# A change to a kernel

A Trainium2 kernel in Tile for eight cores. Each change is traced through the code before it is run; then its result is given, and at the end why.

## The inputs

From the reference program:

~~~python
kernel_name = 'mk_adj_resnorm_d2_adj_r2_90cfc2'
~~~

The reference program's inputs, by name, type and shape, before any split over the cores:

~~~text
x: bfloat16 [4096, 128]
adj: bfloat16 [4096, 4096]
L0_gnn_x2: bfloat16 [4096, 128]
L0_gnn_eps1: bfloat16 [1]
L0_gnn_eps2: bfloat16 [1]
L0_gnn_W1: bfloat16 [3, 128, 128]
L0_gnn_b1: bfloat16 [3, 128]
L0_gnn_W2: bfloat16 [3, 128, 128]
L0_gnn_b2: bfloat16 [3, 128]
L0_gnn_Wm: bfloat16 [128, 256]
L0_gnn_bm: bfloat16 [128]
L1_gnn_gcn_w: bfloat16 [128, 128]
L1_gnn_gcn_b: bfloat16 [128]
L1_gnn_ln_g: bfloat16 [128]
L1_gnn_ln_b: bfloat16 [128]
L1_gnn_w_in: bfloat16 [128, 512]
L1_gnn_conv_w: bfloat16 [256, 4]
L1_gnn_conv_b: bfloat16 [256]
L1_gnn_w_xp: bfloat16 [256, 40]
L1_gnn_w_dt: bfloat16 [8, 256]
L1_gnn_b_dt: bfloat16 [256]
L1_gnn_A_log: bfloat16 [256, 16]
L1_gnn_D_skip: bfloat16 [256]
L1_gnn_w_out: bfloat16 [256, 128]
~~~

## The kernel

This version passes the check below.

~~~python
from contextlib import ExitStack
import concourse.bass as bass
from concourse import mybir
from concourse.libnrt import ArmIdentity
from concourse.masks import make_identity
from concourse.replica_groups import get_dma_mask_from_physical
BF = mybir.dt.bfloat16
F32 = mybir.dt.float32
AF = mybir.ActivationFunctionType
ALU = mybir.AluOpType
GROUP = [list(range(8))]
N = 4096
KB = 32
NS = 2
W = 259
OD, EV = 2, 131
EPS = 1e-5
ARMS = {}
for _k in range(512):
    _a = ArmIdentity(_k, n=512)
    ARMS[(_a.node_id_4, _a.logical)] = _a.pa
def to_first(arm):
    rank = arm.logical % 8
    cores = [ARMS[(arm.node_id_4, arm.logical - rank + r)] for r in range(8)]
    return rank, cores[0], [get_dma_mask_from_physical(c.phys, cores[0].phys) for c in cores]
def input_shard_spec():
    return {}
def kernel(tc, ins, outs):
    nc = tc.nc
    out = outs[0]
    pid_s = nc.sync.partition_id()
    pid_v = nc.vector.partition_id()
    ET = mybir.EngineType
    with (
        tc.tile_pool(name="cst", bufs=1) as cst,
        tc.tile_pool(name="big", bufs=1) as big,
        tc.tile_pool(name="wk", bufs=2) as wk,
        tc.tile_pool(name="ps", bufs=1, space=bass.MemoryType.PSUM) as ps,
        ExitStack() as late,
        tc.manual_schedule(engines={ET.PE, ET.Activation, ET.DVE, ET.Pool, ET.SP}),
    ):
        early = ExitStack()
        st1 = early.enter_context(tc.tile_pool(name="st1", bufs=1))
        ps1 = early.enter_context(tc.tile_pool(name="ps1", bufs=1, space=bass.MemoryType.PSUM))
        def mm(o, l, r, st=True, sp=True):
            nc.tensor.matmul(o, l, r, start=st, stop=sp)
        nc.scalar.preload_act_table_set("natural_log_exp_and_others")
        adj = ins["adj"]
        adj_v = adj[:, :].rearrange("(b p two) k -> b two p k", p=128, two=2)
        adj_n = [st1.tile([128, N], BF, name="adjn", bufs=4) for _ in range(2 * NS)]
        def load_adj(i, pieces, which=None):
            w = N // pieces
            for c in which or range(pieces):
                nc.sync.dma_start(
                    out=adj_n[i][:, c * w:(c + 1) * w],
                    in_=adj_v[bass.ds(pid_s + (i // 2) * 8, 1), i % 2, :, c * w:(c + 1) * w].rearrange("u p k -> (u p) k"),
                )
        xk = st1.tile([128, 16, 2, 128], BF, name="xk")
        x2k = st1.tile([128, 16, 2, 128], BF, name="x2k")
        halo = st1.tile([6, N], BF, name="halo")
        def load_x(t, name):
            v = ins[name][:, :].rearrange("(b p two) f -> p b two f", p=128, two=2)
            for c in range(4):
                nc.sync.dma_start(out=t[:, 4 * c:4 * c + 4], in_=v[:, 4 * c:4 * c + 4])
        load_adj(0, 4)
        wrap = nc.sync.snap((pid_s * 256 + (N - 3)) % N)
        nc.sync.dma_start(out=halo[0:3, :], in_=adj[bass.ds(wrap, 3), :])
        nc.sync.dma_start(out=halo[3:6, :], in_=adj[bass.ds(pid_s * 256 + 2045, 3), :])
        load_x(xk, "x")
        load_adj(1, 4)
        load_x(x2k, "L0_gnn_x2")
        load_adj(2, 4, (0, 1))
        w_nat = cst.tile([128, 8, 128], BF, name="w_nat")
        for t, name in enumerate(("L0_gnn_W1", "L0_gnn_W2")):
            nc.sync.dma_start(out=w_nat[:, 3 * t:3 * t + 3, :], in_=ins[name][:, :, :].rearrange("l o f -> o l f"))
        nc.sync.dma_start(out=w_nat[:, 6:8, :], in_=ins["L0_gnn_Wm"][:, :].rearrange("o (t f) -> o t f", t=2))
        load_adj(2, 4, (2, 3))
        load_adj(3, 2)
        ident = cst.tile([128, 128], BF, name="ident")
        make_identity(nc, ident[:])
        gd = nc.gpsimd.dma_start
        bcol_b = cst.tile([128, 9], BF, name="bcol_b")
        for t, name in enumerate(("L0_gnn_eps1", "L0_gnn_eps2")):
            gd(out=bcol_b[:, 6 + t:7 + t], in_=ins[name][:].rearrange("(u o) -> u o", u=1).to_broadcast([128, 1]))
        for t, name in enumerate(("L0_gnn_b1", "L0_gnn_b2")):
            gd(out=bcol_b[:, 3 * t:3 * t + 3], in_=ins[name][:, :].rearrange("l o -> o l"))
        bm_b = cst.tile([128, 128], BF, name="bm_b")
        gd(out=bm_b[:], in_=ins["L0_gnn_bm"][:].rearrange("(u o) -> u o", u=1).to_broadcast([128, 128]))
        gd(out=bcol_b[:, 8:9], in_=ins["L1_gnn_gcn_b"][:].rearrange("(p o) -> p o", o=1))
        OFF_CB, OFF_DT = 0, 256
        brow = cst.tile([128, 512], BF, name="brow")
        nc.vector.memset(brow[:], 0.0)
        junk0 = ps.tile([128, 512], F32, name="junk0", tag="c", bufs=2)
        for _ in range(8):
            mm(junk0[:], brow[:, 0:128], brow[:])
        w_xp = cst.tile([128, 2, 40], BF, name="w_xp")
        gd(out=w_xp[:], in_=ins["L1_gnn_w_xp"][:, :].rearrange("(a p) k -> p a k", p=128))
        w_in = cst.tile([128, 512], BF, name="w_in")
        gd(out=w_in[:], in_=ins["L1_gnn_w_in"][:, :])
        cw_b = cst.tile([128, 2, 4], BF, name="cw_b")
        w_dt = cst.tile([8, 256], BF, name="w_dt")
        alog_b = cst.tile([128, 4], BF, name="alog_b")
        gcn_w = cst.tile([128, 128], BF, name="gcn_w")
        lng_b = cst.tile([128, 2], BF, name="lng_b")
        dsk_b = cst.tile([128, 2], BF, name="dsk_b")
        w_out = cst.tile([128, 2, 128], BF, name="w_out")
        nc.sync.dma_start(out=cw_b[:], in_=ins["L1_gnn_conv_w"][:, :].rearrange("(a p) k -> p a k", p=128))
        nc.sync.dma_start(out=w_dt[:], in_=ins["L1_gnn_w_dt"][:, :])
        alog_v = ins["L1_gnn_A_log"][:, :].rearrange("(a c h d) n -> c (d n) a h", a=2, c=8, h=2)
        for a in range(2):
            nc.sync.dma_start(out=alog_b[:, 2 * a:2 * a + 2], in_=alog_v[bass.ds(pid_s, 1), :, a, :].rearrange("u p h -> (u p) h"))
        for o, name in ((OFF_CB, "L1_gnn_conv_b"), (OFF_DT, "L1_gnn_b_dt")):
            nc.sync.dma_start(out=brow[0:1, o:o + 256], in_=ins[name][:].rearrange("(u o) -> u o", u=1))
        nc.sync.dma_start(out=gcn_w[:], in_=ins["L1_gnn_gcn_w"][:, :])
        for t, name in enumerate(("L1_gnn_ln_g", "L1_gnn_ln_b")):
            nc.sync.dma_start(out=lng_b[:, t:t + 1], in_=ins[name][:].rearrange("(p o) -> p o", o=1))
        nc.sync.dma_start(out=dsk_b[:], in_=ins["L1_gnn_D_skip"][:].rearrange("(a p) -> p a", p=128))
        nc.sync.dma_start(out=w_out[:], in_=ins["L1_gnn_w_out"][:, :].rearrange("(a p) o -> p a o", p=128))
        ones = cst.tile([128, 256], BF, name="ones")
        nc.vector.memset(ones[:], 1.0)
        mean_m = cst.tile([128, 128], BF, name="mean_m")
        nc.vector.memset(mean_m[:], 1.0 / 128)
        eighth = cst.tile([128, 128], BF, name="eighth")
        nc.vector.memset(eighth[:], 0.125)
        c40 = cst.tile([128, 1], F32, name="c40")
        nc.vector.memset(c40[:], 40.0)
        hmask = cst.tile([128, 8], F32, name="hmask")
        nc.vector.memset(hmask[:], 1.0)
        nc.vector.memset(hmask[:, 0:1], 0.0)
        SW = 4 + NS * 1024
        states = [cst.tile([128, SW], BF, name=f"state{q}") for q in range(4)]
        for q in range(4):
            nc.gpsimd.memset(states[q][:], 0.0)
        CW, BW = 516, 4098
        cb = cst.tile([128, 6 * CW + NS * BW], BF, name="cb")
        BO = [2 * CW, 4 * CW + BW]
        SL = [0, CW, 2 * CW + BW, 3 * CW + BW, 4 * CW + 2 * BW, 5 * CW + 2 * BW]
        CO = [[SL[i] for i in o] for o in ((1, 0, 2, 3), (4, 5, 3, 2))]
        bs = [cb[:, o:o + 2048].rearrange("p (r e m) -> p r e m", r=8, e=2) for o in BO]
        cs = [cb[:, o + 2048:o + 4096].rearrange("p (e r m) -> p e r m", e=2, r=8) for o in BO]
        for o in SL:
            nc.vector.memset(cb[:, o:o + 1], 0.0)
            nc.vector.memset(cb[:, o + 513:o + 514], 0.0)
        for j in range(NS):
            nc.vector.memset(cb[:, BO[j] + 4096:BO[j] + BW], 0.0)
        xs_dt = [cst.tile([128, 8, 128], BF, name=f"xsdt{j}") for j in range(NS)]
        for t in xs_dt:
            nc.vector.memset(t[64:128].rearrange("p r m -> p (r m)"), 0.0)
        xs_du = [cst.tile([32, 8, 256], BF, name=f"xsdu{j}") for j in range(NS)]
        hm = cst.tile([128, 1], F32, name="hm")
        cen_m = cst.tile([128, 128], BF, name="cen_m")
        w_t = cst.tile([128, 8, 128], BF, name="w_t")
        bcol = cst.tile([128, 9], F32, name="bcol")
        xb = cst.tile([128, NS, 2, 128], BF, name="xb")
        def setup_l0():
            nc.vector.tensor_copy(hm[:], hmask[:, bass.ds(pid_v, 1)])
            nc.vector.tensor_tensor(cen_m[:], ident[:], mean_m[:], ALU.subtract)
            pt = ps.tile([128, 8, 128], BF, name="pt", tag="c", bufs=2)
            for i in range(8):
                nc.tensor.transpose(pt[:, i, :], w_nat[:, i, :], ident[:])
            nc.scalar.copy(w_t[:], pt[:])
        def setup_cols():
            nc.vector.tensor_copy(bcol[:], bcol_b[:])
            nc.vector.tensor_scalar(bcol[:, 6:8], bcol[:, 6:8], 2.0, None, ALU.add)
        def setup_res():
            for j in range(NS):
                nc.vector.tensor_tensor(
                    xb[:, j], xk[:, bass.ds(pid_v + 8 * j, 1)].rearrange("p u two f -> p (u two) f"),
                    bm_b[:].unsqueeze(1).to_broadcast([128, 2, 128]), ALU.add)
        e0 = cst.tile([128, 4, 128], BF, name="e0")
        e1 = cst.tile([128, 4, 128], BF, name="e1")
        es = cst.tile([128, 4, 128], BF, name="es")
        sel8 = cst.tile([8, 128], BF, name="sel8")
        rsel = cst.tile([128, 2, 4, 128], BF, name="rsel")
        a_sc = cst.tile([128, 4], F32, name="a_sc")
        mrow = cst.tile([128, W], BF, name="mrow")
        nc.vector.memset(mrow[:], 0.0)
        lnb_m = cst.tile([128, W], BF, name="lnb_m")
        lng = cst.tile([128, 2], F32, name="lng")
        dsk = cst.tile([128, 2], F32, name="dsk")
        cw = cst.tile([128, 2, 4], F32, name="cw")
        diag = cst.tile([128, 4, 2, 128], BF, name="diag")
        w_k = cst.tile([128, 4, 2, 128], BF, name="w_k")
        xdt_t = cst.tile([8, 2, 128], BF, name="xdt_t")
        w_c = cst.tile([128, 2, 256], BF, name="w_c")
        w_bc = cst.tile([128, 2, 2, 128], BF, name="w_bc")
        def setup_bc():
            for t in range(2):
                for a in range(2):
                    nc.gpsimd.tensor_copy(
                        w_bc[:, a, t, :].rearrange("p (d n) -> p d n", n=16),
                        w_xp[:, a, 8 + 16 * t:24 + 16 * t].unsqueeze(1).to_broadcast([128, 8, 16]),
                    )
        def setup_sel():
            for t, e in ((0, e0), (1, e1)):
                nc.gpsimd.tensor_copy(
                    e[:].rearrange("p (a h) (d n) -> p a (h d) n", a=2, n=16),
                    ident[:, 0:64].rearrange("p (a e c) -> p e a c", a=2, e=2)[:, t].unsqueeze(3).to_broadcast([128, 2, 16, 16]),
                )
            nc.gpsimd.tensor_add(es[:], e0[:], e1[:])
            nc.gpsimd.tensor_copy(
                sel8[:].rearrange("p (d n) -> p d n", n=16), ident[0:8, 0:8].unsqueeze(2).to_broadcast([8, 8, 16]))
        def setup_diag():
            nc.gpsimd.tensor_copy(cw[:], cw_b[:])
            for k in range(4):
                for a in range(2):
                    nc.gpsimd.tensor_scalar(diag[:, k, a, :], ident[:], cw[:, a, k:k + 1], 0.0, ALU.mult, ALU.add)
        def setup_wk(k):
            pk = ps.tile([128, 2, 128], F32, name="pk", tag="c", bufs=2)
            for a in range(2):
                mm(pk[:, a, :], ones[:, 0:128], diag[:, k, a, :])
            nc.vector.tensor_tensor(w_k[:, k, :, :], pk[:], w_in[:, 0:256].rearrange("p (a c) -> p a c", a=2), ALU.mult)
        def setup_wc1():
            pt = ps.tile([8, 2, 128], BF, name="pt8", tag="c", bufs=2)
            for a in range(2):
                nc.tensor.transpose(pt[:, a, :], w_xp[:, a, 0:8], ident[:])
            nc.vector.tensor_copy(xdt_t[:], pt[:])
        def setup_wc2():
            pk = ps.tile([128, 2, 256], F32, name="pk2", tag="t", bufs=2)
            for a in range(2):
                mm(pk[:, a, :], xdt_t[:, a, :], w_dt[:])
            nc.vector.tensor_copy(w_c[:], pk[:])
        def setup_rsel(t):
            pt = ps.tile([128, 4, 128], BF, name="pt", tag="t", bufs=2)
            for q in range(4):
                nc.tensor.transpose(pt[:, q, :], (e0, e1)[t][:, q, :], ident[:])
            nc.vector.tensor_copy(rsel[:, t, :, :], pt[:])
        cen_g = cst.tile([128, 128], BF, name="cen_g")
        dg = wk.tile([128, 128], BF, name="dg", bufs=1)
        def setup_cen():
            pg = ps.tile([128, 128], F32, name="pg", tag="t", bufs=2)
            mm(pg[:], cen_m[:], dg[:])
            nc.vector.tensor_copy(cen_g[:], pg[:])
        w_outc = cst.tile([128, 2, 128], BF, name="w_outc")
        def setup_out():
            for a in range(2):
                st = wk.tile([128, 6], F32, name="st")
                nc.vector.bn_stats(st[:], w_out[:, a, :])
                mv = wk.tile([128, 1, 2], F32, name="mv")
                nc.vector.bn_aggr(mv[:, 0, :], st[:])
                nc.vector.tensor_scalar(w_outc[:, a, :], w_out[:, a, :], mv[:, 0, 0:1], None, ALU.subtract)
        def setup_a():
            nc.scalar.activation(a_sc[:], alog_b[:], AF.Exp)
            nc.vector.tensor_scalar(a_sc[:], a_sc[:], -1.0, None, ALU.mult)
            nc.vector.tensor_copy(lng[:], lng_b[:])
            nc.vector.tensor_copy(dsk[:], dsk_b[:])
            nc.vector.tensor_scalar(dg[:], ident[:], lng[:, 0:1], None, ALU.mult)
            for c0, c1 in ((0, OD), (EV - 1, EV)):
                nc.vector.tensor_scalar(mrow[0:1, c0:c1], hm[0:1, :].to_broadcast([1, c1 - c0]), 1e30, -1e30, ALU.mult, ALU.add)
            nc.vector.tensor_copy(lnb_m[:], lng_b[:, 1:2].to_broadcast([128, W]))
            nc.vector.tensor_scalar(lnb_m[:, 0:OD], lnb_m[:, 0:OD], hm[:], None, ALU.mult)
            nc.vector.tensor_scalar(lnb_m[:, EV - 1:EV], lnb_m[:, EV - 1:EV], hm[:], None, ALU.mult)
        adj_t = big.tile([128, KB, NS * W], BF, name="adj_t")
        x_new = cst.tile([128, NS, 2, 128], BF, name="x_new")
        x_all = big.tile([128, 16, 2, 128], BF, name="x_all")
        g_ps = [ps.tile([128, W], F32, name=f"g{j}", tag=f"g{j}") for j in range(NS)]
        axs = [ps1.tile([128, 2, 128], F32, name="ax", tag="ax", bufs=2) for i in range(4)]
        def layer_norm(srcs, dsts, on_act=0):
            n = len(srcs)
            mv = wk.tile([128, n, 2], F32, name="mv")
            for i, src in enumerate(srcs):
                st = wk.tile([128, 6], F32, name="st")
                nc.vector.bn_stats(st[:], src)
                nc.vector.bn_aggr(mv[:, i, :], st[:])
            yield
            lv = wk.tile([128, n, 1], F32, name="lv")
            nc.scalar.activation(lv[:], mv[:, :, 1:2], AF.Ln, bias=EPS)
            nc.scalar.activation(lv[:], lv[:], AF.Exp, scale=-0.5)
            yield
            for i in range(n - on_act, n):
                nb = wk.tile([128, 1], F32, name="nb")
                nc.vector.scalar_tensor_tensor(nb[:], mv[:, i, 0:1], -1.0, lv[:, i, :], ALU.mult, ALU.mult)
                nc.scalar.activation(dsts[i], srcs[i], AF.Identity, bias=nb[:], scale=lv[:, i, :])
            for i in range(n - on_act):
                nc.vector.tensor_scalar(dsts[i], srcs[i], mv[:, i, 0:1], lv[:, i, :], ALU.subtract, ALU.mult)
        def l1_products(i, j, r0=0, r1=8):
            for r in range(r0, r1):
                b, two = (i // 2) * 8 + r, i % 2
                mm(g_ps[j][:], x_all[:, b, two, :], adj_t[:, 2 * b + two, j * W:(j + 1) * W], i == 0 and r == 0, i == 3 and r == 7)
        def tcol(i):
            return (i // 2) * W + (EV, OD)[i % 2]
        def tr(i, b):
            pt = ps.tile([128, 8, 128], BF, name="pt", tag="t", bufs=2)
            for k in range(8):
                kb = b * 8 + k
                src = adj_n[i][:, (kb // 2) * 256:(kb // 2 + 1) * 256].rearrange("p (m two) -> p two m", two=2)[:, kb % 2, :]
                nc.tensor.transpose(pt[:, k, :], src, ident[:])
            dst = adj_t[:, b * 8:(b + 1) * 8, tcol(i):tcol(i) + 128]
            if b % 2 and i < 2:
                nc.scalar.copy(dst, pt[:])
            else:
                nc.vector.tensor_copy(dst, pt[:])
        def prod(i, g):
            t = g // 4
            for kb in range((g % 4) * 8, (g % 4) * 8 + 8):
                mm(axs[i][:, t, :], (xk, x2k)[t][:, kb // 2, kb % 2, :], adj_t[:, kb, tcol(i):tcol(i) + 128], kb == 0, kb == KB - 1)
        def l0_chain(i):
            j, two = i // 2, i % 2
            h2 = wk.tile([128, 2, 128], BF, name="h2")
            nc.vector.tensor_tensor(h2[:], axs[i][:], bcol[:, 6:8].unsqueeze(2).to_broadcast([128, 2, 128]), ALU.mult)
            hs = [h2[:, 0, :], h2[:, 1, :]]
            yield
            for l in range(3):
                for t in range(2):
                    pl = ps.tile([128, 128], F32, name="pl", tag="t" if i == 3 else "c", bufs=2)
                    mm(pl[:], w_t[:, 3 * t + l, :], hs[t])
                    h = wk.tile([128, 128], BF, name=f"h{t}", bufs=3)
                    if t == 0 or i < 3:
                        nc.scalar.activation(h[:], pl[:], AF.Relu, bias=bcol[:, 3 * t + l:3 * t + l + 1])
                    else:
                        nc.vector.tensor_scalar(h[:], pl[:], bcol[:, 3 * t + l:3 * t + l + 1], 0.0, ALU.add, ALU.max)
                    hs[t] = h[:]
                yield
            pl = ps.tile([128, 128], F32, name="pl", tag="t" if i == 3 else "c", bufs=2)
            mm(pl[:], ident[:], xb[:, j, two, :], True, False)
            for t in range(2):
                mm(pl[:], hs[t], w_t[:, 6 + t, :], False, t == 1)
            yield from layer_norm([pl[:]], [x_new[:, j, two, :]])
            dst = x_all[:, j * 8:(j + 1) * 8, two, :]
            with tc.collective(replica_groups=GROUP, shared_outs=[dst], sems=1) as cc:
                (sem,) = cc.sems
                inc = cc.remote_dma_broadcast_einops(dst, x_new[:, j, two, :], remote_sem=sem, repeat="R p f -> S p R f")
                cc.wait_inc(sem, inc, acquire=[dst])
            yield
        def halo_tr(pt, k0, k1):
            for kb in range(k0, k1):
                src = halo[:, (kb // 2) * 256:(kb // 2 + 1) * 256].rearrange("p (m two) -> p two m", two=2)[:, kb % 2, :]
                nc.tensor.transpose(pt[:, kb, :], src, ident[0:6, 0:6])
        def halo_cols(pt):
            for j in range(NS):
                nc.vector.tensor_copy(adj_t[:, :, j * W:j * W + 1], pt[:, :, 3 * j:3 * j + 1])
                nc.vector.tensor_copy(adj_t[:, :, j * W + 1:j * W + 2], pt[:, :, 3 * j + 2:3 * j + 3])
                nc.vector.tensor_copy(adj_t[:, :, j * W + EV - 1:j * W + EV], pt[:, :, 3 * j + 1:3 * j + 2])
        setup_sel()
        setup_bc()
        setup_diag()
        for b in range(4):
            tr(0, b)
        pth = ps.tile([128, KB, 6], BF, name="pth", tag="c", bufs=2)
        for g in range(4):
            halo_tr(pth, 8 * g, 8 * g + 8)
            prod(0, g)
        tr(1, 0)
        halo_cols(pth)
        tr(1, 1)
        prod(1, 0)
        tr(1, 2)
        prod(1, 1)
        tr(1, 3)
        prod(1, 2)
        prod(0, 4)
        prod(1, 3)
        for g in range(5, 8):
            prod(0, g)
        setup_cols()
        c0, c1, c2, c3 = (l0_chain(i) for i in range(4))
        next(c0)
        tr(2, 0)
        prod(1, 4)
        tr(2, 1)
        prod(1, 5)
        setup_l0()
        prod(1, 6)
        tr(2, 2)
        prod(1, 7)
        next(c0)
        next(c1)
        tr(2, 3)
        setup_res()
        prod(2, 0)
        next(c0)
        prod(2, 1)
        tr(3, 0)
        next(c0)
        prod(2, 2)
        tr(3, 1)
        next(c0)
        prod(2, 3)
        prod(2, 4)
        next(c0)
        prod(2, 5)
        next(c0)
        next(c1)
        tr(3, 2)
        prod(2, 6)
        next(c1)
        tr(3, 3)
        prod(2, 7)
        next(c2)
        next(c1)
        prod(3, 0)
        next(c1)
        prod(3, 1)
        next(c1)
        prod(3, 2)
        prod(3, 3)
        next(c1)
        next(c2)
        prod(3, 4)
        next(c2)
        prod(3, 5)
        next(c2)
        prod(3, 6)
        next(c2)
        prod(3, 7)
        next(c2)
        next(c3)
        next(c2)
        l1_products(0, 0, 0, 4)
        next(c3)
        l1_products(0, 0, 4, 8)
        next(c3)
        l1_products(0, 1, 0, 4)
        next(c3)
        l1_products(0, 1, 4, 8)
        next(c3)
        setup_wk(0)
        setup_wk(1)
        l1_products(1, 0, 0, 2)
        next(c3)
        l1_products(1, 0, 2, 8)
        next(c3)
        setup_wk(2)
        setup_wk(3)
        l1_products(2, 0, 0, 4)
        setup_wc1()
        l1_products(2, 0, 4, 8)
        setup_a()
        setup_wc2()
        l1_products(3, 0)
        early.close()
        sc = late.enter_context(tc.tile_pool(name="sc", bufs=2, reuse_waits="tile"))
        ps2 = late.enter_context(tc.tile_pool(name="ps2", bufs=1, space=bass.MemoryType.PSUM, reuse_waits="tile"))
        zg = cst.tile([128, NS, 2, 2, 128], BF, name="zg")
        skip = cst.tile([128, NS, 2, 2, 128], BF, name="skip")
        kept = {}
        def chain(j):
            def pst(shape, name, tag=None):
                return ps.tile(shape, F32, name=name, tag=tag or ("c", "t")[j], bufs=2)
            gt = wk.tile([128, W], BF, name="gt")
            nc.scalar.copy(gt[:], g_ps[j][:])
            yield
            ph = pst([128, W], "ph")
            if j == 0:
                mm(ph[:], ones[:, 0:128], mrow[:], True, False)
            mm(ph[:], gcn_w[:], gt[:], j == 1, True)
            hr = wk.tile([128, W], BF, name="hr")
            if j == 0:
                nc.scalar.activation(hr[:], ph[:], AF.Relu, bias=bcol[:, 8:9])
            else:
                nc.vector.tensor_scalar(hr[:], ph[:], bcol[:, 8:9], 0.0, ALU.add, ALU.max)
            yield
            pc = pst([128, W], "pc")
            mm(pc[:], cen_m[:], hr[:])
            sq = wk.tile([128, W], BF, name="sq")
            if j == 0:
                nc.scalar.activation(sq[:], pc[:], AF.Square)
                pc = pst([128, W], "pcg")
                mm(pc[:], cen_g[:], hr[:])
            else:
                pcs = wk.tile([128, W], BF, name="pcs", bufs=1)
                nc.vector.tensor_copy(pcs[:], pc[:])
                yield
                nc.vector.tensor_tensor(sq[:], pcs[:], pcs[:], ALU.mult)
                pc = pcs
            yield
            pv = pst([128, W], "pv")
            mm(pv[:], mean_m[:], sq[:])
            rs = wk.tile([128, W], F32, name="rsw")
            nc.scalar.activation(rs[:], pv[:], AF.Ln, bias=EPS)
            nc.scalar.activation(rs[:], rs[:], AF.Exp, scale=-0.5)
            yield
            hn = wk.tile([128, W], BF, name="hn")
            nc.vector.tensor_tensor(hn[:], pc[:], rs[:], ALU.mult)
            h = wk.tile([128, W], BF, name="hln")
            if j == 0:
                nc.vector.tensor_tensor(h[:], hn[:], lnb_m[:], ALU.add)
            else:
                nc.vector.tensor_scalar(h[:], hn[:], lng[:, 0:1], lng[:, 1:2], ALU.mult, ALU.add)
            yield
            taps = ((OD - 2, EV - 1, OD - 1, EV), (EV - 1, OD - 1, EV, OD))
            ev = wk.tile([128, 2, 256], F32, name="ev")
            u = wk.tile([128, 2, 2, 128], BF, name="u")
            uf = u[:].rearrange("p a e m -> p a (e m)")
            pxs = []
            for a in range(2):
                px = pst([128, 2, 128], "px")
                pxf = px[:].rearrange("p e m -> p (e m)")
                mm(pxf, brow[:, OFF_CB + a * 128:OFF_CB + (a + 1) * 128], ones[:, 0:256], True, False)
                for e in range(2):
                    for k in range(4):
                        mm(px[:, e, :], w_k[:, k, a, :], h[:, taps[e][k]:taps[e][k] + 128], False, e == 1 and k == 3)
                if j == 0:
                    nc.vector.tensor_scalar(ev[:, a, :], pxf, -40.0, None, ALU.max)
                pxs.append(pxf)
            yield
            def cap(a):
                if j:
                    nc.scalar.activation(ev[:, a, :], pxs[a], AF.Relu, bias=40.0)
            def exp1(a):
                nc.scalar.activation(ev[:, a, :], ev[:, a, :], AF.Exp, scale=-1.0, bias=40.0 if j else 0.0)
            def ln1(a):
                nc.scalar.activation(ev[:, a, :], ev[:, a, :], AF.Ln, bias=1.0)
            def sigm(a):
                nc.scalar.activation(ev[:, a, :], ev[:, a, :], AF.Exp, scale=-1.0)
            for f, a in (((cap, 0), (exp1, 0), (cap, 1), (ln1, 0), (exp1, 1), (sigm, 0), (ln1, 1), (sigm, 1)) if j else
                         ((exp1, 0), (ln1, 0), (exp1, 1), (sigm, 0), (ln1, 1), (sigm, 1))):
                f(a)
            for a in range(2):
                nc.vector.tensor_tensor(uf[:, a, :], pxs[a], ev[:, a, :], ALU.mult)
                if j == a:
                    pd = pst([128, 2, 256], "pd", "c")
                    for o in range(2):
                        mm(pd[:, o, :], brow[:, OFF_DT + o * 128:OFF_DT + (o + 1) * 128], ones[:, 0:256], o == 0, False)
                    if j == 0:
                        for o in range(2):
                            mm(pd[:, o, :], w_c[:, 0, o * 128:(o + 1) * 128], uf[:, 0, :], False, False)
                if j == 0 or a == 0:
                    yield
            yield
            for o, a in ((0, 1), (1, 1)) if j == 0 else ((0, 0), (1, 0), (0, 1), (1, 1)):
                mm(pd[:, o, :], w_c[:, a, o * 128:(o + 1) * 128], uf[:, a, :], False, a == 1 and o == 1)
            if j == 1:
                yield
            pbc = pst([128, 2, 256], "pbc", "c")
            for t in range(2):
                for a in range(2):
                    mm(pbc[:, t, :], w_bc[:, a, t, :], uf[:, a, :], a == 0, a == 1)
            bcb = wk.tile([128, 4, 128], BF, name="bcb")
            if j == 0:
                for t in range(2):
                    nc.vector.tensor_copy(bcb[:, 2 * t:2 * t + 2], pbc[:, t].rearrange("p (e m) -> p e m", e=2))
            yield
            av = wk.tile([128, 2, 256], F32, name="av")
            sdt = wk.tile([128, 2, 2, 128], BF, name="sdt")
            sdu = wk.tile([128, 2, 2, 128], BF, name="sdu")
            parts = [slice(0, 2)] if j else [slice(0, 1), slice(1, 2)]
            for p in parts:
                nc.scalar.activation(av[:, p], pd[:, p], AF.Abs)
            for p in parts:
                nc.scalar.activation(av[:, p], av[:, p], AF.Exp, scale=-1.0)
            if j:
                yield
            for p in parts:
                nc.scalar.activation(av[:, p], av[:, p], AF.Ln, bias=1.0)
            yield
            if j:
                nc.scalar.copy(bcb[:], pbc[:].rearrange("p t (e m) -> p (t e) m", e=2))
                yield
            for p in parts:
                nc.vector.scalar_tensor_tensor(sdt[:, p].rearrange("p a e m -> p a (e m)"), pd[:, p], 0.0, av[:, p], ALU.max, ALU.add)
            yield
            for p in parts:
                nc.vector.tensor_tensor(sdu[:, p], sdt[:, p], u[:, p], ALU.mult)
            kept[j] = (h, u, bcb, sdu, sdt)
            yield
        def exchange(j):
            dt_d, du_d = xs_dt[j][0:64, :, :], xs_du[j][:]
            b_d, c_d = bs[j], cs[j]
            with tc.collective(replica_groups=GROUP, shared_outs=[dt_d, du_d, b_d, c_d], sems=4) as cc:
                s0, s1, s2, s3 = cc.sems
                yield
                h, u, bcb, sdu, sdt = kept[j]
                def send_b():
                    return cc.remote_dma_broadcast_einops(b_d, bcb[:, 0:2, :], remote_sem=s2, repeat="R p g m -> S p R g m")
                def send_t():
                    return cc.remote_dma_broadcast_einops(
                        dt_d, sdt[:].rearrange("p a e m -> p (a e) m"), remote_sem=s0,
                        rearrange="R (S c) g m -> S (g c) R m", sizes=dict(S=8))
                def send_u():
                    return cc.remote_dma_broadcast_einops(
                        du_d, sdu[:].rearrange("p a e m -> p a (e m)"), remote_sem=s1,
                        rearrange="R (S c) a f -> S (a c) R f", sizes=dict(S=8))
                if j == 0:
                    inc_b, inc_t, inc_u = send_b(), send_t(), send_u()
                else:
                    inc_u, inc_t, inc_b = send_u(), send_t(), send_b()
                inc_c = cc.remote_dma_broadcast_einops(c_d, bcb[:, 2:4, :], remote_sem=s3, repeat="R p g m -> S p g R m")
                cc.wait_inc(s0, inc_t, acquire=[dt_d])
                cc.wait_inc(s1, inc_u, acquire=[du_d])
                cc.wait_inc(s2, inc_b, acquire=[b_d])
                cc.wait_inc(s3, inc_c, acquire=[c_d])
            yield
        skz = cst.tile([128, 2, 2, 128], BF, name="skz")
        gates = {}
        def gate_cb(j):
            pr = wk.tile([128, 128], BF, name="pr", bufs=1)
            bcb = kept[j][2]
            nc.gpsimd.tensor_tensor(pr[:], bcb[:, 0, :], bcb[:, 2, :], ALU.mult)
            yield
            pcb = ps.tile([128, 128], F32, name="pcb", tag="c", bufs=2)
            mm(pcb[:], eighth[:], pr[:])
            cbs = wk.tile([128, 128], F32, name=f"cbs{j}", bufs=1)
            if j:
                nc.scalar.copy(cbs[:], pcb[:])
            else:
                nc.vector.tensor_copy(cbs[:], pcb[:])
            gates["cb", j] = cbs
        def gate_tcb(j):
            tcb = wk.tile([128, 2, 128], BF, name="tcb", bufs=1)
            nc.gpsimd.tensor_tensor(
                tcb[:], kept[j][3][:, :, 0, :], gates["cb", j][:].unsqueeze(1).to_broadcast([128, 2, 128]), ALU.mult)
            gates["tcb", j] = tcb
        def gate_z(j):
            h, u, bcb, sdu, sdt = kept[j]
            pz = ps.tile([128, 2, 2, 128], F32, name="pz", tag="c", bufs=2)
            for a in range(2):
                for e in range(2):
                    mm(pz[:, a, e, :], w_in[:, 256 + a * 128:384 + a * 128], h[:, (EV, OD)[e]:(EV, OD)[e] + 128])
            pzf = pz[:].rearrange("p a e m -> p a (e m)")
            nc.scalar.copy(zg[:, j].rearrange("p a e m -> p a (e m)"), pzf)
            yield
            ez = wk.tile([128, 2, 256], F32, name="ez", tag="av")
            nc.scalar.activation(ez[:], pzf, AF.Relu, bias=40.0)
            yield
            nc.scalar.activation(ez[:], ez[:], AF.Exp, scale=-1.0, bias=40.0)
            yield
            nc.scalar.activation(ez[:], ez[:], AF.Ln, bias=1.0)
            yield
            sg = wk.tile([128, 2, 256], BF, name=f"sg{j}", bufs=1)
            nc.scalar.activation(sg[:], ez[:], AF.Exp, scale=-1.0)
            gates[j] = sg
            yield
        def gate_u(j):
            u = kept[j][1]
            for a in range(2):
                if j:
                    nc.scalar.mul(skip[:, j, a], u[:, a], dsk[:, a:a + 1])
                else:
                    nc.vector.tensor_scalar(skip[:, j, a], u[:, a], dsk[:, a:a + 1], None, ALU.mult)
        def gate_skip(j):
            (nc.vector if j else nc.gpsimd).tensor_tensor(
                skip[:, j, :, 0, :], skip[:, j, :, 0, :], gates["tcb", j][:], ALU.add)
        def gate_mul(eng, z, sg):
            eng.tensor_tensor(z, z, sg, ALU.mult)
        def by_row(j):
            return gates[j][:].rearrange("p a (e m) -> p a e m", e=2)
        def gate_skz():
            for e in range(2):
                nc.vector.tensor_tensor(skz[:, :, e, :], skip[:, 1, :, e, :], zg[:, 1, :, e, :], ALU.mult)
        steps = [(j, hf, q) for j in range(NS) for hf in range(2) for q in range(4)]
        NST = len(steps)
        live = {}
        def s_dma(s, n):
            j, hf, q = steps[s]
            r0 = 4 * hf
            ur = sc.tile([128, 2, 1024], BF, name="ur", bufs=2)
            for k in range(n):
                nc.sync.dma_start(
                    out=ur[:, k],
                    in_=xs_du[j][8 * (q + k):8 * (q + k) + 8, r0:r0 + 4, :].rearrange("p r f -> p (r f)").unsqueeze(1).to_broadcast([8, 16, 1024]))
                live[s + k] = dict(ur=ur)
        def s_exp(s, between=None):
            j, hf, q = steps[s]
            d = live[s]
            xf = xs_dt[j][:, 4 * hf:4 * hf + 4, :].rearrange("p r m -> p (r m)")
            pa = ps2.tile([128, 2, 512], F32, name="pa")
            mm(pa[:, 0, :], e0[:, q, :], xf)
            mm(pa[:, 1, :], e1[:, q, :], xf)
            if between:
                between()
            psm = ps.tile([128, 512], F32, name="psm", tag="g0")
            mm(psm[:], es[:, q, :], xf)
            d["a01"] = sc.tile([128, 2, 512], BF, name="a01", bufs=3)
            nc.scalar.activation(d["a01"][:], pa[:], AF.Exp, scale=a_sc[:, q:q + 1])
            d["ap"] = sc.tile([128, 512], F32, name="ap", bufs=3)
            nc.scalar.activation(d["ap"][:], psm[:], AF.Exp, scale=a_sc[:, q:q + 1])
        def s_bb(s, n=1):
            j, hf, q = steps[s]
            bbs = sc.tile([128, 2, 4, 2, 128], BF, name="bb", bufs=2)
            for k in range(n):
                live[s + k]["bb"] = bbs[:, k]
            b = bs[j][:, 4 * hf:4 * hf + 4]
            if s == 0:
                for e in range(2):
                    nc.vector.tensor_tensor(bbs[:, 0, :, e, :], live[0]["sel"][e], b[:, :, e, :], ALU.mult)
            else:
                nc.vector.tensor_tensor(
                    bbs[:, 0:n].rearrange("p k r e m -> p k (r e m)"), live[s]["ur"][:, 0:n],
                    b.rearrange("p r e m -> p (r e m)").unsqueeze(1).to_broadcast([128, n, 1024]), ALU.mult)
        def s_sel():
            live[0]["sel"] = []
            for e in range(2):
                o = ps.tile([128, 4, 128], F32, name="sel", tag="c", bufs=2)
                mm(o[:], sel8[:], xs_du[0][0:8, 0:4, e * 128:(e + 1) * 128])
                live[0]["sel"].append(o[:])
        def s_w(s):
            j, hf, q = steps[s]
            d = live[s]
            d["w"] = sc.tile([128, 512], BF, name="w", bufs=3)
            (nc.vector if s == 0 else nc.gpsimd).tensor_tensor(
                d["w"][:].rearrange("p (r m) -> p r m", r=4), d["bb"][:, :, 0, :],
                d["a01"][:, 1, :].rearrange("p (r m) -> p r m", r=4), ALU.mult)
        def s_cas(s):
            j, hf, q = steps[s]
            d = live[s]
            nc.gpsimd.tensor_tensor(
                cb[:, CO[j][q] + 1:CO[j][q] + 513], cs[j][:, 0, 4 * hf:4 * hf + 4, :].rearrange("p r m -> p (r m)"), d["a01"][:, 0, :], ALU.mult)
        def s_beta(s):
            d = live[s]
            d["pb"] = ps.tile([128, 512], F32, name="pb", tag="t", bufs=2)
            mm(d["pb"][:].rearrange("p (r m) -> p r m", r=4), ident[:], d["bb"][:, :, 1, :], True, False)
            mm(d["pb"][:], ident[:], d["w"][:], False, True)
        def s_scan(s):
            j, hf, q = steps[s]
            d = live[s]
            st = states[q]
            o = (2 * j + hf) * 512
            init = 0.0 if o == 0 else st[:, o + 1:o + 2]
            nc.vector.tensor_tensor_scan(st[:, o + 2:o + 514], d["ap"][:], d["pb"][:], init, ALU.mult, ALU.add)
        def s_y(s):
            j, hf, q = steps[s]
            d = live[s]
            st = states[q]
            o = (2 * j + hf) * 512
            d["y"] = sc.tile([128, 2, 514], BF, name="y")
            c_lo, c_hi = CO[j][q], BO[j] + 3072 + 512 * hf
            if s == NST - 2:
                nc.gpsimd.tensor_tensor(d["y"][:, 1, 0:256], cb[:, c_hi:c_hi + 256], st[:, o + 2:o + 258], ALU.mult)
                nc.vector.tensor_tensor(d["y"][:, 0, 0:514], cb[:, c_lo:c_lo + 514], st[:, o:o + 514], ALU.mult)
                nc.vector.tensor_tensor(d["y"][:, 1, 256:512], cb[:, c_hi + 256:c_hi + 512], st[:, o + 258:o + 514], ALU.mult)
                return
            for m0, m1 in ((0, 514),) if s < NST - 1 else ((0, 258), (258, 514)):
                ca = cb[:, c_lo + m0:c_lo + m1]
                sa = st[:, o + m0:o + m1]
                c = bass.AP(ca.tensor, ca.offset, [list(ca.ap[0]), [c_hi - c_lo, 2], [1, m1 - m0]])
                sv = bass.AP(sa.tensor, sa.offset, [list(sa.ap[0]), [2, 2], [1, m1 - m0]])
                nc.vector.tensor_tensor(d["y"][:, :, m0:m1], c, sv, ALU.mult)
        ys = {}
        def s_out(s, half=None):
            j, hf, q = steps[s]
            d = live[s]
            split = s >= NST - 4
            for h in range(2 if split else 1):
                if half not in (None, h):
                    continue
                if q == 0:
                    live["yp", h] = ps.tile([128, 512], F32, name="yp", tag=f"g{1 - h}")
                yp = live["yp", h]
                y = d["y"]
                m0, m1 = (256 * h, 256 * h + 256) if split else (0, 512)
                if s == NST - 2:
                    if h == 0:
                        for e, g in ((0, 0), (0, 1), (1, 1), (1, 0)):
                            mm(live["yp", g][:, 0:256], rsel[:, e, q, :], y[:, e, 256 * g + 1 - e:256 * g + 257 - e], False, False)
                    continue
                mm(yp[:, 0:m1 - m0], rsel[:, 1, q, :], y[:, 1, m0:m1], q == 0, False)
                mm(yp[:, 0:m1 - m0], rsel[:, 0, q, :], y[:, 0, m0 + 1:m1 + 1], False, q == 3)
                if q == 3:
                    if hf == 0:
                        ys[j] = sc.tile([64, 8, 128], BF, name="ys")
                    yd = ys[j][:, 4 * hf + m0 // 128:4 * hf + m1 // 128, :].rearrange("p r m -> p (r m)")
                    nc.scalar.copy(yd, yp[0:64, 0:m1 - m0])
        yrs, pos = {}, {}
        fas = [sc.tile([128, 8, 256], BF, name=f"fa{j}", bufs=1) for j in range(NS)]
        odd = sc.tile([128, NS, 128], BF, name="odd", bufs=1)
        def y_bcast(j, cc, sem):
            yr = yrs[j]
            inc = cc.remote_dma_broadcast_einops(
                yr[:], ys[j][:], remote_sem=sem, rearrange="R (g c) S m -> S (R c) g m", sizes=dict(g=4))
            cc.wait_inc(sem, inc, acquire=[yr[:]])
        def send_y(j):
            yrs[j] = sc.tile([128, 4, 128], BF, name="yr")
            with tc.collective(replica_groups=GROUP, shared_outs=[yrs[j][:]], sems=1) as cc:
                yield
                y_bcast(j, cc, cc.sems[0])
            yield
        def finale():
            yrs[1] = sc.tile([128, 4, 128], BF, name="yr")
            outs_ = [yrs[1][:]] + [t[:, 1:8, 0:128] for t in fas] + [t[:, :, 128:256] for t in fas]
            with tc.collective(replica_groups=GROUP, shared_outs=outs_, sems=2 * NS + 3) as cc:
                yield
                y_bcast(1, cc, cc.sems[2 * NS + 2])
                out_early(0)
                out_y(0)
                gate_skip(1)
                gate_mul(nc.vector, zg[:, 1, :, 1, :], by_row(1)[:, :, 1, :])
                gate_skz()
                out_early(1)
                out_y(1)
                out_norm(0)
                out_send(0, cc)
                out_store(0, cc)
                out_norm(1)
                out_send(1, cc)
                out_store(1, cc)
                out_done(cc)
                cc.wait_inc(
                    cc.sems[2 * NS + 1], NS * nc.gpsimd.remote_dma_broadcast_local_sem_inc,
                    acquire_for_writing=[odd[:]], block_collective=True)
            yield
        def out_early(j):
            pos[j] = [ps.tile([128, 128], F32, name=f"po{e}", tag="tc"[j], bufs=2)[:] for e in range(2)]
            for e in range(2):
                out_part(j, e)
        def out_part(j, e):
            mm(pos[j][e], ident[:], x_new[:, j, e, :], True, False)
            for a in range(2 if j else 0):
                mm(pos[j][e], skz[:, a, e, :], w_outc[:, a, :], False, False)
        def out_y(j):
            ygs = [sc.tile([128, 2, 128], BF, name=f"yg{e}") for e in range(2)]
            yr = yrs[j][:].rearrange("p (a e) m -> p a e m", e=2)
            if j == 0:
                for e in range(2):
                    nc.vector.tensor_tensor(ygs[e][:], yr[:, :, e, :], skip[:, j, :, e, :], ALU.add)
                gate_mul(nc.vector, zg[:, 0, :, 1, :], by_row(0)[:, :, 1, :])
            for e in range(2):
                nc.vector.tensor_tensor(ygs[e][:], ygs[e][:] if j == 0 else yr[:, :, e, :], zg[:, j, :, e, :], ALU.mult)
            for e in range(2):
                for a in range(2):
                    mm(pos[j][e], ygs[e][:, a, :], w_outc[:, a, :], False, a == 1)
        def out_norm(j):
            dsts = [fas[j][:, 0, 0:128], odd[:, j, :]]
            var = wk.tile([128, 2], F32, name="var")
            for e in range(2):
                nc.scalar.activation(dsts[e], pos[j][e], AF.Square, scale=128.0 ** -0.5, accum_out=var[:, e:e + 1])
            rstd = wk.tile([128, 2], F32, name="rstd")
            nc.scalar.activation(rstd[:], var[:], AF.Ln, bias=EPS)
            nc.scalar.activation(rstd[:], rstd[:], AF.Exp, scale=-0.5)
            nc.scalar.mul(dsts[0], pos[j][0], rstd[:, 0:1])
            nc.vector.tensor_scalar(dsts[1], pos[j][1], rstd[:, 1:2], None, ALU.mult)
        def out_send(j, cc):
            fa, sem = fas[j], cc.sems[j]
            for arm in tc.SwitchCoreId([ET.Pool]):
                rank, first, masks = to_first(arm)
                if rank:
                    cc.remote_dma(
                        fa[:, rank, 0:128], fa[:, 0, 0:128], remote_sem=sem,
                        pid=first.pnc, routing_id=first.rid, dma_engine_mask=masks[rank], local_sem=cc.sems[NS])
            inc = cc.remote_dma_broadcast_einops(
                fa[:, :, 128:256], odd[:, j, :], remote_sem=cc.sems[NS + 1 + j], repeat="R p f -> S p R f",
                local_sem=cc.sems[2 * NS + 1])
            cc.wait_inc(cc.sems[NS + 1 + j], inc, acquire=[fa[:, :, 128:256]])
        def out_store(j, cc):
            fa, sem = fas[j], cc.sems[j]
            for arm in tc.SwitchCoreId([ET.Pool, ET.SP]):
                rank, first, masks = to_first(arm)
                if rank == 0:
                    cc.wait_inc(sem, sum(m.bit_count() for m in masks[1:]), acquire=[fa[:, 1:8, 0:128]])
                    nc.sync.dma_start(
                        out=out[j * 2048:(j + 1) * 2048, :].rearrange("(r p two) f -> p r (two f)", p=128, two=2), in_=fa[:])
        def out_done(cc):
            for arm in tc.SwitchCoreId([ET.Pool]):
                rank, first, masks = to_first(arm)
                if rank:
                    cc.wait_inc(
                        cc.sems[NS], NS * masks[rank].bit_count(),
                        acquire_for_writing=[t[:, 0, 0:128] for t in fas], block_collective=True)
        c0, c1 = chain(0), chain(1)
        junk = ps2.tile([128, 2, 512], F32, name="junk", tag="pa")
        junks = [junk[:, 0, :]]
        def warm(n=1):
            for _ in range(n):
                mm(junks[-1], ident[:], adj_t[:, 0, 0:512])
        next(c0)
        setup_cen()
        l1_products(1, 1, 0, 2)
        next(c0)
        setup_out()
        l1_products(1, 1, 2, 7)
        next(c0)
        l1_products(1, 1, 7, 8)
        l1_products(2, 1, 0, 3)
        next(c0)
        l1_products(2, 1, 3, 8)
        l1_products(3, 1)
        next(c1)
        next(c0)
        next(c0)
        next(c1)
        setup_rsel(0)
        next(c1)
        warm(1)
        next(c0)
        next(c1)
        next(c0)
        setup_rsel(1)
        next(c1)
        next(c0)
        next(c0)
        next(c1)
        next(c0)
        next(c1)
        next(c0)
        next(c0)
        x0 = exchange(0)
        next(x0)
        next(x0)
        next(x0, None)
        cb0 = gate_cb(0)
        next(cb0)
        warm(3)
        next(cb0, None)
        gate_u(0)
        gate_tcb(0)
        gate_skip(0)
        next(c1)
        def bg_gen():
            yield from gate_z(0)
            next(cb1, None)
            yield from gate_z(1)
        bg = bg_gen()
        cb1 = gate_cb(1)
        junks.append(ps.tile([128, 512], F32, name="junk2", tag="g1")[:])
        s_dma(1, 1)
        s_dma(2, 2)
        live[0] = {}
        s_exp(0, s_sel)
        warm(2)
        s_exp(1)
        s_bb(0)
        s_w(0)
        s_cas(0)
        s_beta(0)
        next(c1)
        next(c1)
        s_bb(1)
        LAST = NST - 1
        for s in range(LAST):
            if s % 2 == 0 and s + 4 < NST:
                s_dma(s + 4, 2)
            if s == 1:
                next(c1)
            if s == 2:
                s_out(0)
                s_out(1)
            if s + 2 < NST:
                s_exp(s + 2)
            if s == 1:
                next(c1)
            if s == LAST - 2:
                s_out(s - 2)
            if 3 <= s <= 7 or (s > 8 and s % 4):
                next(bg, None)
            if s > 2 and s % 2 == 0:
                s_out(s - 2 if s < LAST - 1 else s - 1)
            if s == LAST - 3:
                s_bb(s + 2, 2)
            s_scan(s)
            if s == 2:
                next(c1)
            if s % 2 == 0 and s + 2 < LAST - 1:
                s_bb(s + 2, 2)
            if s == 2:
                next(c1)
            if s == LAST - 1:
                s_cas(LAST)
                s_scan(LAST)
                s_y(s)
            elif s % 2:
                s_y(s - 1)
                s_y(s)
            if s < LAST - 2:
                s_w(s + 1)
                s_cas(s + 1)
                s_beta(s + 1)
                if 2 < s < LAST - 3 and s % 2 == 0:
                    s_out(s - 1)
            elif s == LAST - 2:
                s_w(s + 1)
                s_beta(s + 1)
                s_w(LAST)
                s_cas(s + 1)
                junks.append(ps2.tile([128, 2, 512], F32, name="junk3", tag="pa")[:, 0, :])
                s_beta(LAST)
                s_out(s - 1)
            else:
                for _ in bg:
                    pass
                gate_u(1)
                gate_tcb(1)
                gate_mul(nc.gpsimd, zg[:, 1, :, 0, :], by_row(1)[:, :, 0, :])
                warm(4)
                s_out(s)
                s_y(LAST)
                s_out(LAST)
            if s == 0:
                next(c1)
                next(c1)
                x1 = exchange(1)
                next(x1)
            if s == 2:
                next(x1)
                next(x1, None)
            if s == 6:
                next(cb1)
            if s in (7, 12):
                open_y = finale() if s > 8 else send_y(0)
                next(open_y)
            if s == 8:
                gate_mul(nc.gpsimd, zg[:, 0, :, 0, :], by_row(0)[:, :, 0, :])
            if s == 9:
                next(open_y)
                next(open_y, None)
        next(open_y)
        next(open_y, None)
~~~

## The check

Each version is built for the chip and then run in the instruction-level simulator with its race detector on. The run must end, and the outputs must be finite and agree with the reference within bounds. A version can fail by a data race, a semaphore race, a deadlock, NaN or inf, wrong values, a read of memory that it has not written, or a refusal by the build. The simulator fills memory that was never written with NaN and refuses most reads of bytes that still belong to an earlier tile. Tile gives a tile its slot at its first write; tiles of one tag take their slots in the order in which the code first writes them, while other ready work may be reordered; a deadlock over slots is found when the kernel is built.

## Change 1, to the kernel above

~~~diff
--- before.py
+++ after.py
@@ -874,7 +874,6 @@
         next(c0)
         next(c1)
         next(c0)
-        setup_rsel(1)
         next(c1)
         next(c0)
         next(c0)
@@ -889,7 +888,8 @@
         next(x0, None)
         cb0 = gate_cb(0)
         next(cb0)
-        warm(3)
+        setup_rsel(1)
+        warm(1)
         next(cb0, None)
         gate_u(0)
         gate_tcb(0)
~~~

### Trace

1. Diff, in order.
 - Hunk 1 removes `setup_rsel(1)` from between two `next(c0)`/`next(c1)` calls. It touches one `ps` tile `pt`, tag "t" (bufs=2), four PE transposes of `e1`, and a VectorE copy into `rsel[:, 1]`.
 - Hunk 2 puts that call after the first `next(cb0)` and cuts `warm(3)` to `warm(1)`. It touches tag "t" at a later position and the `junk` tile of `ps2`, tag "pa".

2. `warm(1)`. It issues `mm(junks[-1], ident[:], adj_t[:, 0, 0:512])`, and `junks` holds only `junk[:, 0, :]` there. Two fewer matmuls write a tile that nothing reads. Dropping them removes no wait another consumer needs: `pcb` is ordered by `pr` from Pool. Closed.

3. Data of `rsel[:, 1]`. Does any read come before the new write? `rsel` is read only in `s_out`, first called at s == 2 of the loop, after both positions. `e1` is written in `setup_sel`, early. The transposes take BF inputs to a BF `pt` of [128, 4, 128], 1 KiB, one bank; VectorE reads it from PSUM, which is legal. Closed by `if s == 2: s_out(0)`.

4. Which tiles of tag "t" surround the new position? `chain(1)` takes `("c", "t")[j]`, so its default tag is "t". Its resumes, counted by yields with j = 1:
 - 1: `gt`.
 - 2: `ph`.
 - 3: `pc`, copied to `pcs`.
 - 4: `sq`.
 - 5: `pv`.
 - 6: `hn`, `h`.
 - 7: `px` for a = 0 and `px` for a = 1, then yield.
 - 8: `cap`, `exp1`, ..., then `nc.vector.tensor_tensor(uf[:, 0, :], pxs[0], ev[:, 0, :], ALU.mult)`, yield.
 - 9: the same multiply for a = 1, and `pd` with tag "c".

5. Calls of `next(c1)` before `exchange(0)`: after `l1_products(3, 1)` (1), after two `next(c0)` (2), after `setup_rsel(0)` (3), after `warm(1)` and a `next(c0)` (4), right after the removed line (5), after two `next(c0)` (6), after one more (7). Then two `next(c0)` follow, and `x0 = exchange(0)`. The next call, (8), is the one after `gate_skip(0)`. So at the new position `c1` is suspended after resume 7.

6. Slot state there. The "t" sequence is `ph`, `pt` of rsel(0), `pc`, `pv`, `px`(0), `px`(1), and now `pt` of rsel(1). With bufs=2, `px`(0) and `px`(1) hold both slots. Is either released before the new `pt` is written? For j = 1 the `if j == 0` maximum in resume 7 does not run, so resume 7 only writes them. Their readers are `nc.scalar.activation(ev[:, a, :], pxs[a], AF.Relu, bias=40.0)` and the two multiplies, all in resumes 8 and 9. Nothing in `exchange(0)`, `gate_cb(0)` or `kept` reads them. Neither slot is free.

7. Can the readers run first? `tc.manual_schedule` names PE, Activation, DVE, Pool and SP, which leaves the written order on each engine. On VectorE the order is `nc.vector.tensor_copy(rsel[:, t, :, :], pt[:])` for t = 1, later the multiply on `pxs[0]`. The copy waits for the PE transposes; the transposes wait for the slot of `px`(0); that slot waits for the multiply, which stands behind the copy on VectorE. The Trainium skill's PSUM page states that the VectorE queue is strict FIFO, so the multiply cannot pass the copy. The cycle is closed: PE transpose, VectorE copy, VectorE multiply, slot.

8. Could ScalarE alone free `px`(0)? `cap(0)` may run, but the release needs every accessor, and the last one is the VectorE multiply. No escape there.

9. Does the old position have the same cycle? There `c1` stood after resume 4. The two tiles before `pt` were rsel(0)'s `pt`, whose copy is issued, and `pc`, whose only reader `nc.vector.tensor_copy(pcs[:], pc[:])` came in resume 3. Both were releasable. The next "t" tile after `px`(1) was `pb` of `s_beta(0)`, after resume 8, which frees `px`(0). `pb` of `s_beta(1)` comes after resume 9, which frees `px`(1). Those pairings fitted; the moved `pt` breaks them.

10. Remaining places. `pcb` uses tag "c", untouched. No semaphore or DMA moves. No new memory is added.

11. Weighing. The only fault found is the slot cycle on tag "t". It holds on every schedule that keeps the written order and precedes any execution, since slot deadlocks are found when the kernel is built. Forecast: the build reports a deadlock around the moved `pt`, `px` of `chain(1)` and VectorE.

Verdict before the run: it deadlocks (chance of passing: 3 in 100).

### Result

The version deadlocked.

~~~text
concourse.bass_interp.DeadlockException: Deadlock detected!
Tile pt_1201 (needed by I-1202, InstMatmult from kernel.py::226) is waiting for a slot of tag 't' of pool 'ps' (bufs=2); all of that tag's slots are held by px_1165, px_1175.
Tile ur_1275 (needed by I-1276, InstDMACopy from kernel.py::649) is waiting for a slot of tag 'ur' (without tag= or offset=, a tile's tag is its name) of pool 'sc' (bufs=2); all of that tag's slots are held by ur_1227, ur_1229.
If the tiles on a line above must be live at the same time, raise bufs= for their tag or give some of them another tag.
Core 0, ins I-1203, InstMatmult from kernel.py::226 deadlocked waiting for instruction I-1202, InstMatmult from kernel.py::226 to start in instruction I-1203
Core 0, ins I-1204, InstMatmult from kernel.py::226 deadlocked waiting for instruction I-1203, InstMatmult from kernel.py::226 to start in instruction I-1204
Core 0, ins I-1206, InstTensorCopy from kernel.py::227 deadlocked waiting for instruction I-1203, InstMatmult from kernel.py::226 to complete in instruction I-1206
Core 0, ins I-1206, InstTensorCopy from kernel.py::227 deadlocked waiting for instruction I-1205, InstMatmult from kernel.py::226 to complete in instruction I-1206
Core 0, ins I-1206, InstTensorCopy from kernel.py::227 deadlocked waiting for instruction I-1204, InstMatmult 
~~~

## Trying a fix

Steps 6 and 7 found it: pt_1201 is the moved `pt` of `setup_rsel(1)`, px_1165 and px_1175 are the `px` tiles of `chain(1)`, and I-1206 is the blocked VectorE copy. The `ur` line follows from it. At that point tag "c" has free slots.

~~~diff
--- before.py
+++ after.py
@@ -222,5 +222,5 @@
             nc.vector.tensor_copy(w_c[:], pk[:])
         def setup_rsel(t):
-            pt = ps.tile([128, 4, 128], BF, name="pt", tag="t", bufs=2)
+            pt = ps.tile([128, 4, 128], BF, name="pt", tag="tc"[t], bufs=2)
             for q in range(4):
                 nc.tensor.transpose(pt[:, q, :], (e0, e1)[t][:, q, :], ident[:])
~~~

The last two "c" tiles before the moved call are `pd` and `pbc` of `chain(0)`, whose readers are all issued. The new `pt` is released by its own copy before the two `sel` tiles need slots, and "t" regains its old sequence. The tile needs 1 KiB of a bank that "c" already has. The risk is one extra tile shifting the slots of `pcb`, `sel` and `pd`, whose releases all stand earlier in order. Chance of passing: 93 in 100.

The patched version passed the check.

The run confirms that the patched version passes the check; it was not run on a chip. The patch leaves `ur` alone and the version passes, so the `ur` line followed from the first. Tag "t" did not regain its whole old sequence, as the try said: the old one had the `pt` of `setup_rsel(1)` between `pc` and `pv`, and now that tile is absent. The order from `pv` through the two `px` tiles to the first `pb` is as before. The patch cures the fault for the check, and keeps the later call and `warm(1)`. It gives up the separation of that `pt` from tag "c": the first `sel` tile now takes its slot and waits for its copy. Another way, not run, is to keep tag "t" and to place the call after the two `next(c1)` that precede `s_bb(1)`, where both `px` tiles have had their last reader written.

## Why change 1 failed

The rule is slot order against engine order: a tile must not wait for a slot whose last reader stands, on an in-order engine, behind an instruction that needs that tile. `tc.manual_schedule` lists DVE, and the Trainium skill's PSUM page gives VectorE a strict FIFO queue. Before the change, the two "t" tiles in front of the moved `pt` already had their reading copies in the written order.

On a chip. The build stops while the instructions are being ordered, so no program exists and nothing reaches a chip.

The trace in hindsight. The forecast was right, by the right cause. Steps 5 to 7 decided it, and they hold. Step 8's finding that ScalarE cannot free the slot alone agrees with the holders printed. Step 9's pairing of the `pb` tiles with resumes 8 and 9 is confirmed by the code, and the kernel before the change passed with it. The trace named no second fault, and the patched version showed none.

To carry over. When a call that takes a PSUM tile is moved among interleaved generators under a fixed engine order, list the preceding tiles of its tag at the new position. Check that each reader of the tile whose slot is taken is written before any instruction on that reader's engine that depends on the new tile.
